# A change to a kernel

A Trainium2 kernel in raw Bass. Each change is traced through the code before it is run; then its result is given, and at the end why.

## The inputs

From the reference program:

~~~python
kernel_name = 'mk_gnn_preln_d2_gnn_r8_59b4fa'
~~~

The reference program's inputs, by name, type and shape:

~~~text
x: float32 [6250, 128]
src: int32 [106250]
dst: int32 [106250]
edge_type_16: int32 [106250]
L0_gnn_W1: float32 [128, 128]
L0_gnn_b1: float32 [128]
L0_gnn_W2: float32 [128, 128]
L0_gnn_b2: float32 [128]
L1_gnn_edge_emb_W: float32 [16, 32]
L1_gnn_msg_W: float32 [128, 160]
L1_gnn_msg_b: float32 [128]
L1_gnn_upd_W: float32 [128, 128]
L1_gnn_upd_b: float32 [128]
L1_gnn_ln_g: float32 [128]
L1_gnn_ln_b: float32 [128]
~~~

## The kernel

This version passes the check below. Parts that the changes do not touch are left out, as marked.

~~~python
import concourse.bass as bass
from concourse import mybir
from contextlib import ExitStack
P = 128
C = 8
GE = C * P
GROUPS_STEP = 4
STEPS_MAIN = 13
BLOCK_C = GROUPS_STEP * C
GROUPS = 2 * STEPS_MAIN * GROUPS_STEP
def gnn_program(nc, N, x, src, dst, first_dst, etype_cols, etype, W1T, b1, W2T, b2, embT, msgWT, msg_b,
                updWT, upd_b, ln_g, ln_b, out):
# ... lines 13 to 19 left out
    F = x.shape[1]
    TILES = x.shape[0] // P
    SPILL = 3
    BUCKETS = TILES + SPILL
    ETD, TYPES = embT.shape
    LAYERS = 3
    B = STEPS_MAIN
    FIRST_GROUP = B * GROUPS_STEP
    BLOCK_COLS = (B + 1) * BLOCK_C
    WIN_G, WIN_B = P, 2 * P
    WINDOWS = TILES + 1
    COLS = WINDOWS * P + P
    UNITS = []
    while sum(map(len, UNITS)) < BUCKETS:
        at = sum(map(len, UNITS))
        UNITS.append(range(at, at + (7 if len(UNITS) < 4 else 6)))
    U, J = len(UNITS), 7
    R = 13
    assert sum(map(len, UNITS)) == BUCKETS == 4 * R and U % 2 == 0
    assert N + WIN_G <= COLS and N - 1 + WIN_B <= COLS
# ... lines 40 to 45 left out
    with ctx:
        def sb(name, shape, dt=fp32):
            return ctx.enter_context(nc.sbuf_tensor(name, shape, dt))
        def sem(name):
            return ctx.enter_context(nc.semaphore(name))
        def sems(name, n):
            return [sem(f"{name}{k}") for k in range(n)]
        tab = [nc.dram_tensor(f"table{k}", (TILES * P, F if k == 2 else K3 * F), fp32 if k == 2 else bf16,
                              kind="Internal").ap() for k in range(LAYERS)]
        tab_v = [t.rearrange("(t p) f -> p t f", p=P) for t in tab]
        src_tab = nc.dram_tensor("src_tab", (B + 1, BUCKETS, P), bf16, kind="Internal").ap()
        type_tab = nc.dram_tensor("type_tab", (B + 1, BUCKETS, P), bf16, kind="Internal").ap()
# ... lines 58 to 69 left out
        slot_dst = sb("slot_dst", [P, (B + 1) * BUCKETS])
        far_max = sb("far_max", [P, 1])
        far_one = sb("far_one", [P, 1])
        flag = sb("flag", [1, 1], i32)
        far_w = sb("far_w", [P, C])
        fb_idx_cols = sb("fb_idx_cols", [P, C], i32)
# ... lines 76 to 81 stand in the diff
        type_no = sb("type_no", [K3 * TYPES, 1])
        third = sb("third", [K3 * TYPES, 1])
        masks = sb("masks", [K3 * TYPES, K3])
# ... lines 85 to 89 left out
        w1 = sb("w1", [P, F])
        w2 = sb("w2", [P, F])
        wm = sb("wm", [P, F])
        wt = sb("wt", [ETD, F])
        wu = sb("wu", [P, F])
        emb = sb("emb", [ETD, K3, TYPES])
        rows_b = sb("rows_b", [1, 4, F])
        g_all = sb("g_all", [P, F])
        b_all = sb("b_all", [P, F])
        type_f = sb("type_f", [K3 * TYPES, 2, F])
        type_p = sb("type_p", [K3 * TYPES, K3, F], bf16)
        type_rows = sb("type_rows", [K3 * TYPES, F], bf16)
        idx = [sb(f"idx{s}", [P, C], i32) for s in range(2)]
        rows = [sb(f"rows{s}", [P, C, K3 * F], bf16) for s in range(2)]
        rows_f = [r[:, :, :].rearrange("p c f -> p (c f)")[:, 0:2 * GE].bitcast(fp32).rearrange("p (c f) -> p c f", f=F)
# ... lines 105 to 108 left out
        src_in = [sb(f"src_in{s}", [P, J * P], bf16) for s in range(2)]
        src_hot = [sb(f"src_hot{s}", [P, J * P], bf16) for s in range(2)]
# ... lines 111 to 113 left out
        xres = x_or_cnt[:, 0:TILES * F].rearrange("p (t f) -> p t f", f=F)
        htab = sb("htab", [P, TILES, K3 * F], bf16)
# ... lines 116 to 130 left out
        def carver(region):
            at = [0]
            def take(shape, dt=fp32, size=4):
                a, at[0] = carve(region, at[0], shape, dt, size)
                return a
            return take
        region_a = sb("region_a", [P, 6300])
# ... lines 138 to 144 stand in the diff
        rslot = [take([P, n, F]) for _, n in HALVES]
        oslot = [take([P, n, F]) for _, n in HALVES]
        has_in = [take([1, n * P]) for _, n in HALVES]
        rinv = [take([P, n * P]) for _, n in HALVES]
        region_b = sb("region_b", [P, 7500])
        take = carver(region_b)
        BC, T = BLOCK_C, TILES
        in_tile = take([P, T, BC], fp16, 2)
        seen = take([P, T, BC], fp16, 2)
        prod = take([P, T, BC], fp16, 2)
        scan_mask = take([P, T, BC], fp16, 2)
        coded = take([P, 2 * BUCKETS, BC], fp16, 2)
        slot_hot = take([P, BC, P], fp16, 2)
        code_i = take([P, 3 * BUCKETS], i32)
        code_f = take([P, 2, BUCKETS])
        code_T = take([BUCKETS, 2 * P], bf16, 2)
        sort_small = take([P, 4, BC])
        split_codes = [take([P, 2, BC], fp16, 2) for _ in range(2)]
        take = carver(region_b)
        types_in = [take([K3 * TYPES, GE], i32) for _ in range(2)]
        types_hot = [take([K3 * TYPES, GE], bf16, 2) for _ in range(2)]
        btypes_in = [take([K3 * TYPES, J * P], bf16, 2) for _ in range(2)]
        btypes_hot = [take([K3 * TYPES, J * P], bf16, 2) for _ in range(2)]
        tile_cols = sb("tile_cols", [P, T], fp16)
        banks = ctx.enter_context(nc.psum_tensor("banks", [P, 8, 512], fp32))
        sum_ps = [banks[:, 0, 2 * s * P:(2 * s + 1) * P] for s in range(2)]
        cnt_ps = [banks[:, 0, (2 * s + 1) * P:(2 * s + 2) * P] for s in range(2)]
        bsum_ps = banks[:, 2, 0:WIN_B]
        bcnt_ps = banks[:, 1, 0:WIN_B]
        before_ps = banks[:, 3, 0:T]
# ... lines 175 to 182 stand in the diff
        edges_in = sem("edges_in")
        x_in = sem("x_in")
        weights_in = sem("weights_in")
# ... lines 186 to 197 left out
        types_hot_ready = sems("types_hot_ready", 4)
        types_done = sems("types_done", 4)
        pre_ready = sems("pre_ready", 4)
        msgs_ready = sems("msgs_ready", 4)
        added = sems("added", 5)
        counted = sems("counted", 5)
        src_loaded = sems("src_loaded", U)
        src_hot_ready = sem("src_hot_ready")
        dst_hot_ready = sem("dst_hot_ready")
        unit_picked = sem("unit_picked")
# ... lines 208 to 217 stand in the diff
        table_done = sem("table_done")
        code_f_ready = sem("code_f_ready")
        code_T_done = sem("code_T_done")
# ... lines 221 to 227 left out
        fb_pre = sem("fb_pre")
# ... lines 229 to 249 left out
        scaled = sems("scaled", 2)
        out_ready = sems("out_ready", 2)
        stored = sems("stored", 2)
# ... lines 253 to 259 stand in the diff
            if peel:
                step(0, True)
            with eng.Fori(1 if peel else 0, n) as i:
# ... lines 263 to 279 left out
        class Count:
            def __init__(self, eng, layer, b, first, own=()):
                self.eng, self.layer, self.b, self.first = eng, layer, b, first
                self.K = b + layer * B
                self.have = {}
                self.none = first and layer == 0
                if not first:
                    for times, plus in [(1, 0), (1, 1)] + [(U, k) for k in range(-1, U + 1)] + list(own):
                        self(times, plus)
            def __call__(self, times, plus):
                if self.first:
                    return times * self.K + plus
                if (times, plus) not in self.have:
                    self.have[times, plus] = self.eng.snap(self.eng.to_reg(self.K * times + plus))
                return self.have[times, plus]
            def unit(self, u, last_step=False, since=0):
                return self(U, u + 1 - (U if last_step else 0) - since * B * U)
            def bucket(self, t):
                return self(BUCKETS // R, t // R + 1)
            def here(self, times=1):
                return self(times, times)
            def before(self, times=1):
                return self(times, 0)
# ... lines 303 to 305 left out
        def nodes(i, h):
            t0, n = HALVES[h]
# ... lines 308 to 313 stand in the diff
        def _(sp):
            sp.dma_start(src_all[:, 0:GROUPS * C], src).then_inc(edges_in, 16)
# ... lines 316 to 320 left out
            for to, w in ((w1, W1T), (w2, W2T), (wm, msgWT[0:F, :]), (wt, msgWT[F:F + ETD, :]), (wu, updWT)):
                sp.dma_start(to[:, :], w).then_inc(weights_in, 16)
            for k in range(K3):
                sp.dma_start(emb[:, k, :], embT).then_inc(weights_in, 16)
            for k, b in enumerate((b1, b2, msg_b, upd_b)):
# ... lines 326 to 328 left out
            def store_codes(b, n):
                sp.wait_ge(code_T_ready, n)
                for k, to in enumerate((src_tab, type_tab)):
                    sp.dma_start(to[bass.ds(b, 1), :, :].rearrange("a t s -> (a t) s"), code_T[:, k * P:(k + 1) * P])\
                        .then_inc(code_T_stored, 16)
            def load_types(to, g, done):
                sp.dma_start(to, etype[bass.ds(g, 1), :, :].rearrange("a r e -> (a r) e")).then_inc(done, 16)
            def store_table(layer):
                def step(i, first):
# ... lines 338 to 341 left out
                    for h, (_, n) in enumerate(HALVES):
# ... lines 343 to 346 left out
            def load_rinv(layer):
                for h in range(2):
                    sp.wait_ge(rinv_stored[h], 16 * STEPS)
                sp.wait_ge(added[4], (layer + 1) * B)
                def step(i, first):
                    for h, (_, n) in enumerate(HALVES):
# ... lines 353 to 357 left out
            for layer in range(LAYERS):
# ... lines 359 to 365 left out
                def step(b, first):
                    c = Count(sp, layer, b, first, [(32, 32)] if layer == 0 else [])
                    for u in range(U):
                        if layer == 0:
                            sp.wait_ge(code_T_stored, c(32, 32))
                        if not (c.none and u < 2):
                            sp.wait_ge(src_hot_ready, c.unit(u - 2))
                        slots = len(UNITS[u]) * P
                        flat = lambda t: t[bass.ds(b, 1), UNITS[u][0]:UNITS[u][-1] + 1, :].rearrange("a t s -> a (t s)")\
# ... lines 375 to 379 left out
                        if layer == 2 and u % 2 == 0:
                            gi = u // 2
                            if gi > 1 or not first:
                                sp.wait_ge(types_hot_ready[(gi + 2) % 4], b if gi < 2 else b + 1)
# ... lines 384 to 386 left out
                loop(sp, B, step, peel=layer != 1)
            sp.wait_ge(far_known, 1)
            with sp.If(sp.value_load(flag[0:1, 0:1], min_val=0, max_val=P) > 0):
                sp.wait_ge(added[4], LAYERS * B)
# ... lines 391 to 403 left out
            sp.wait_ge(code_T_stored, 32 * (B + 1))
        @block.gpsimd
        def _(pool):
            def iota(to, pattern, base, mult):
                nc.gpsimd.iota(to, pattern, base=base, channel_multiplier=mult,
                               allow_small_or_imprecise_dtypes=True).then_inc(consts, 1)
# ... lines 410 to 415 stand in the diff
            iota(part_i[:, 0:1], [[0, 1]], 0, 1)
            nc.gpsimd.memset(ones_b[:, :], 1.0).then_inc(consts, 1)
# ... lines 418 to 426 left out
            def second_parts(layer):
                def step(i, first):
                    for h in range(2):
                        pool.wait_ge(rest_h[h], i + (layer * STEPS + 1))
                        nc.gpsimd.tensor_copy(htab[:, tiles(i, h), part(1)], rslot[h]).then_inc(second_h[h], 1)
# ... lines 432 to 435 left out
            def gather(layer, to, cols, done):
                for c in range(C):
                    nc.gpsimd.indirect_dma_start(
                        out=to[:, c, :], out_offset=None, in_=tab[layer],
                        in_offset=bass.IndirectOffsetOnAxis(ap=cols[:, c:c + 1], axis=0)).then_inc(done, 16)
            second_parts(0)
            for layer in range(LAYERS):
                to = rows_f if layer == 2 else rows
                def step(b, first):
                    c = Count(pool, layer, b, first)
                    for gi in range(GROUPS_STEP):
                        table_complete(layer)
                        pool.wait_ge(idx_ready[gi], c.here())
                        if not (c.none and gi < 2):
                            pool.wait_ge(summed[(gi + 2) % 4], c.before() if gi < 2 else c.here())
                        gather(layer, to[gi % 2], idx[gi % 2], gathered[gi])
                loop(pool, B, step, peel=layer == 0)
# ... lines 453 to 455 left out
                with pool.If(far_n > 0):
                    def fb_step(g, first):
# ... lines 458 to 460 left out
                        gather(layer, to[0], fb_idx_cols, fb_gathered)
# ... lines 462 to 464 left out
            def residual(i, first):
                for h in range(2):
                    pool.wait_ge(scaled[h], i + 1)
                    nc.gpsimd.tensor_tensor(oslot[h], oslot[h], xres[:, tiles(i, h), :], ALU.add).then_inc(out_ready[h], 1)
            loop(pool, STEPS, residual)
        @block.scalar
        def _(act):
            def normalise(i, h, to, func, inp, k):
                t0, n = HALVES[h]
                for j in range(n):
                    t = bass.ds(i * STEP + (t0 + j), 1)
                    last = nc.scalar.activation(to[h][:, j:j + 1, :], inp(j, t), func,
                                                bias=nmr[k][:, t], scale=rstd[k][:, t])
                return last
# ... lines 479 to 482 left out
            def first_parts(i, h, layer, what, value):
                what.then_inc(h_ready[h], 1)
                act.wait_ge(h_ready[h], i * 2 + (layer * 2 * STEPS + 1))
                nc.scalar.activation(htab[:, tiles(i, h), part(0)], value[h], ACT.Copy).then_inc(h_ready[h], 1)
            x_tiles = lambda j, t: xres[:, t, :]
            act.wait_ge(consts, CONSTS)
            make_std(1)
            def first_rows(i, first):
                for h in range(2):
                    if not first:
                        act.wait_ge(rest_h[h], i)
                    first_parts(i, h, 0, normalise(i, h, hslot, ACT.Relu, x_tiles, 0), hslot)
# ... lines 495 to 501 stand in the diff
                            for j, t in enumerate(UNITS[u]):
                                act.wait_ge(pick_done[t % R], c.bucket(t))
                                nc.scalar.activation(picked[u % 2][:, j, :], pick_ps[t % 4], ACT.Copy)\
# ... lines 505 to 519 stand in the diff
                if layer == 2:
                    act.wait_ge(far_known, 1)
                    with act.If(act.value_load(flag[0:1, 0:1], min_val=0, max_val=P) > 0):
                        def fb_step(g, first):
                            act.wait_ge(fb_pre, g + 1)
                            nc.scalar.activation(rows_f[0], rows_f[0], ACT.Relu).then_inc(fb_msgs, 1)
                        loop(act, GROUPS, fb_step)
                def layer0_rows(i, first):
                    for h in range(2):
                        act.wait_ge(post_done[h], i + 1)
                        act.wait_ge(rest_h[h], i + STEPS)
                        first_parts(i, h, 1, nc.scalar.activation(hslot[h], post_ps[h][:, 0:HALVES[h][1], :], ACT.Relu),
                                    hslot)
                def layer1_rows(i, first):
                    for h in range(2):
                        if not first:
                            act.wait_ge(tr_done[h], i)
                        normalise(i, h, hslot, ACT.Relu, x_tiles, 1).then_inc(z_ready[h], 1)
                    for h in range(2):
# ... lines 539 to 542 left out
                        first_parts(i, h, 2, nc.scalar.activation(oslot[h], post_ps[h][:, 0:HALVES[h][1], :], ACT.Copy),
# ... lines 544 to 549 left out
            act.wait_ge(added[4], LAYERS * B)
            def input_again(i, first):
                for h in range(2):
                    if not first:
                        act.wait_ge(post_read[h], i + STEPS)
                    normalise(i, h, hslot, ACT.Relu, x_tiles, 1).then_inc(h_ready[h], 1)
# ... lines 556 to 564 left out
        def _(pe):
            def mm(to, left, right, start=True, stop=True):
                return nc.tensor.matmul(to, left, right, start=start, stop=stop)
            pe.wait_ge(weights_in, WEIGHT_LOADS)
            pe.wait_ge(consts, CONSTS)
            mm(setup_ps[0:K3 * TYPES, 0:F], emb[:, :, :].rearrange("e k t -> e (k t)"), wt[:, :]).then_inc(setup_done, 1)
            def window_sum(layer, s):
                for c in range(C):
                    if layer == 2:
                        last = mm(sum_ps[s], rows_f[s][:, c, :], hot[s][:, c, :], c == 0, c == C - 1)
                        continue
                    for k in range(K3):
                        last = mm(sum_ps[s], rows[s][:, c, part(k)], hot_b[s][:, c, :],
                                  (c, k) == (0, 0), (c, k) == (C - 1, K3 - 1))
                return last
            def window_count(s):
                for c in range(C):
# ... lines 582 to 588 stand in the diff
                for c in range(BLOCK_C):
                    last = mm(before_ps, below[:, :], in_tile[:, :, c], c == 0, c == BLOCK_C - 1)
                last.then_inc(before_done, 1)
            def sort_table(n):
                pe.wait_ge(coded_ready, n)
                for c in range(BLOCK_C):
                    last = mm(table_ps, slot_hot[:, c, :], coded[:, :, c], c == 0, c == BLOCK_C - 1)
                last.then_inc(table_done, 1)
            def sort_turn(n, before):
                pe.wait_ge(consts, CONSTS)
                pe.wait_ge(code_f_ready, n)
                if before is not None:
                    pe.wait_ge(code_T_ready, before)
                for k in range(2):
                    last = nc.tensor.transpose(code_T_ps[:, k * P:(k + 1) * P], code_f[:, k, :], ident[:, :])
                last.then_inc(code_T_done, 1)
            def pick(layer, c, u, j):
                t, slots = UNITS[u][j], slice(j * P, (j + 1) * P)
                left = src_hot[u % 2][:, slots]
# ... lines 608 to 620 stand in the diff
                for k in range(K3):
                    last = mm(bsum_ps, picked[u % 2][:, j, part(k)], right, begin and k == 0, end and k == K3 - 1)
                return last
# ... lines 624 to 627 left out
            for layer in range(LAYERS):
                def unit(c, u):
                    if u < U:
                        pe.wait_ge(src_hot_ready, c.unit(u))
                    if u > 0:
                        pe.wait_ge(dst_hot_ready, c.unit(u - 1))
                    if u == 1 and not c.none:
# ... lines 635 to 647 stand in the diff
                        return
                    for j in range(J):
                        if u < U and j < len(UNITS[u]):
                            t = UNITS[u][j]
                            if t >= 4 or not c.none:
                                pe.wait_ge(pick_read[(t - 4) % R], c.bucket(t - 4))
                            pick(layer, c, u, j).then_inc(pick_done[t % R], 1)
                        if u > 0 and j < len(UNITS[u - 1]):
                            t = UNITS[u - 1][j]
                            pe.wait_ge(pick_read[t % R], c.bucket(t))
                            last = slot_sum(layer, u - 1, j)
                    if u > 0:
                        last.then_inc(unit_summed, 1)
                def step(b, first):
# ... lines 662 to 677 stand in the diff
                        if layer == 0 and u == 3:
                            sort_table(SORT_N(c))
                        if layer == 0 and u == 4:
                            sort_turn(SORT_N(c), c(1, 1))
                        if gi is None:
                            continue
                        pe.wait_ge(hot_ready[gi], c.here())
                        if not (c.none and gi < 2):
                            seen_at = c.before() if gi < 2 else c.here()
                            pe.wait_ge(added[(gi + 2) % 4], seen_at)
                            if layer == 0:
                                pe.wait_ge(counted[(gi + 2) % 4], seen_at)
                        if layer == 0:
                            window_count(gi % 2)
                        if layer == 2:
                            pe.wait_ge(msgs_ready[gi], b + 1)
                        else:
                            pe.wait_ge(gathered[gi], c.here(16 * C))
                        window_sum(layer, gi % 2).then_inc(summed[gi], 1)
                    unit(c, U)
# ... lines 698 to 701 left out
                loop(pe, B, step, peel=layer != 1)
                if layer == 0:
                    pe.wait_ge(far_ready, 1)
                    mm(setup_ps[0:1, F:F + 1], far_one[:, 0:1], ones[:, 0:1]).then_inc(setup_done, 1)
                    pe.wait_ge(far_known, 1)
                    far_n = pe.value_load(flag[0:1, 0:1], min_val=0, max_val=P)
                with pe.If(far_n > 0):
                    def fb_group(g, first):
                        if layer == 2:
                            pe.wait_ge(fb_types_hot, g + 1)
                            type_rows_of_group(0).then_inc(fb_types_done, 1)
# ... lines 713 to 723 left out
                def node_products(h, left, weight, bias, bias_left):
                    for j in range(HALVES[h][1]):
                        at = slice(j * P, (j + 1) * P)
                        mm(post_ps[h][:, j, :], left[h][:, at], weight[:, :], True, False)
                        last = mm(post_ps[h][:, j, :], bias_left(h, at), rows_b[0:1, bias, :], False, True)
                    return last
# ... lines 730 to 742 left out
                if layer == 1:
                    def source_part(i, first):
                        for h, (_, n) in enumerate(HALVES):
# ... lines 746 to 748 left out
                            for j in range(n):
                                last = nc.tensor.transpose(tr_ps[h][:, j * P:(j + 1) * P], hslot[h][:, j, :], ident[:, :])
                            last.then_inc(tr_done[h], 1)
# ... lines 752 to 758 left out
        def _(dve):
# ... lines 760 to 765 left out
            def tile_stats(source, i, h):
                t0, n = HALVES[h]
                for j in range(n):
                    t = bass.ds(i * STEP + (t0 + j), 1)
                    last = V.bn_stats(stats[:, t, :], source[:, t, :])
                return last
            def mean_and_var():
# ... lines 773 to 781 left out
                V.scalar_tensor_tensor(out=var[:, :], in0=var[:, :], scalar=1.0 / F, in1=std[:, :],
                                       op0=ALU.mult, op1=ALU.add).then_inc(stats_ready, 1)
# ... lines 784 to 788 left out
            def later_parts(i, layer, value, before=lambda i: None):
                n = i + layer * STEPS
                for h in range(2):
                    dve.wait_ge(h_ready[h], i * 2 + (layer * 2 * STEPS + 2))
                    V.tensor_tensor(rslot[h], value[h], htab[:, tiles(i, h), part(0)], ALU.subtract).then_inc(rest_h[h], 1)
# ... lines 794 to 838 left out
            def sort_codes(b, n):
# ... lines 840 to 850 left out
                steps.done(V.scalar_tensor_tensor(out=slot, in0=spill, scalar=float(-P), in1=rank,
                                                  op0=ALU.mult, op1=ALU.add))
                steps.wait()
                own = dve.value_load(first_tile[0:1, bass.ds(b * GROUPS_STEP, 1)], min_val=0, max_val=TILES - SPILL)
                for k in range(2):
                    for at, m, code, tiles_of in ((k * BUCKETS, T, split_codes[0], in_tile),
                                                  (k * BUCKETS + T, SPILL, split_codes[1], in_tile[:, bass.ds(own, SPILL), :])):
# ... lines 858 to 861 left out
            def sort_slots(b, n):
                dve.wait_ge(table_done, n)
                M = BUCKETS
# ... lines 865 to 869 left out
            def sort_turned(b, n, stored_before):
                dve.wait_ge(code_T_done, n)
                if stored_before is not None:
# ... lines 873 to 875 left out
            dve.wait_ge(consts, CONSTS)
# ... lines 877 to 895 left out
            product = setup_ps[0:K3 * TYPES, 0:F]
            chained(lambda: V.tensor_copy(type_p[:, 0, :], product),
                    lambda: V.tensor_tensor(type_f[:, 0, :], product, type_p[:, 0, :], ALU.subtract),
                    lambda: V.tensor_copy(type_p[:, 1, :], type_f[:, 0, :]),
                    lambda: V.tensor_tensor(type_p[:, 2, :], type_f[:, 0, :], type_p[:, 1, :], ALU.subtract),
                    lambda: V.tensor_scalar(type_f[:, 0, :], type_p[:, 0, :], masks[:, 0:1], None, ALU.mult),
                    lambda: V.scalar_tensor_tensor(out=type_f[:, 1, :], in0=type_p[:, 1, :], scalar=masks[:, 1:2],
                                                   in1=type_f[:, 0, :], op0=ALU.mult, op1=ALU.add))
            V.scalar_tensor_tensor(out=type_rows[:, :], in0=type_p[:, 2, :], scalar=masks[:, 2:3], in1=type_f[:, 1, :],
                                   op0=ALU.mult, op1=ALU.add).then_inc(type_rows_ready, 1)
# ... lines 906 to 909 left out
            def make_hot(layer, s, cols):
                to = hot[s][:, :, :] if layer == 2 else hot_b[s]
                return V.tensor_tensor(to, (columns if layer == 2 else columns_b)[:, :].unsqueeze(1).broadcast_to([P, C, P]),
# ... lines 913 to 918 stand in the diff
                    if layer > 0:
                        dve.wait_ge(mean_ready[h], layer * 2 * STEPS)
                chained(lambda: V.memset(agg[:, :], 0.0))
# ... lines 922 to 928 stand in the diff
                        if layer == 2 and not (first and u < 2):
                            dve.wait_ge(unit_picked, c.unit(u - 2, since=2))
                        elif layer < 2 and not (c.none and u < 2):
                            t = UNITS[u - 2][-1] - (0 if u >= 2 else BUCKETS)
                            dve.wait_ge(pick_done[t % R], c.bucket(t))
# ... lines 934 to 936 left out
                        V.tensor_scalar(src_hot[s][:, 0:m * P], src_in[s][:, 0:m * P], part_no[:, 0:1], None, ALU.is_equal)\
                            .then_inc(src_hot_ready, 1)
# ... lines 939 to 946 stand in the diff
                        base = dve.value_load(base_all[0:1, bass.ds(at, 1)], min_val=0, max_val=N)
                        before = c.before() if n == 0 else c.here()
                        window = bass.ds(base, size)
                        if not (c.none and n == 0):
                            dve.wait_ge(added[n - 1], before)
                        V.tensor_tensor(agg[:, window], agg[:, window], ps, ALU.add).then_inc(added[n], 1)
                        if layer == 0:
                            if not (c.none and n == 0):
                                dve.wait_ge(counted[n - 1], before)
                            V.tensor_tensor(cnt[:, window], cnt[:, window], cps, ALU.add).then_inc(counted[n], 1)
                    def group_hot(gi):
                        g = b * GROUPS_STEP + (FIRST_GROUP + gi)
                        if not (c.none and gi < 2):
                            dve.wait_ge(summed[(gi + 2) % 4], c.before() if gi < 2 else c.here())
                        make_hot(layer, gi % 2, rel[:, bass.ds(g * C, C)]).then_inc(hot_ready[gi], 1)
                        if layer == 2:
                            dve.wait_ge(types_loaded[gi], b * 16 + 16)
                            if gi > 1 or not first:
                                dve.wait_ge(types_done[(gi + 2) % 4], b if gi < 2 else b + 1)
                            make_types_hot(gi % 2).then_inc(types_hot_ready[gi], 1)
                    def group_rows(gi):
                        g = b * GROUPS_STEP + (FIRST_GROUP + gi)
                        dve.wait_ge(gathered[gi], c.here(16 * C))
                        V.tensor_copy(idx[gi % 2][:, :], src_all[:, bass.ds((g + 2) * C, C)])\
# ... lines 971 to 1001 stand in the diff
                                sort_tiles(b + 1, n)
                            elif u == 1:
                                sort_ranks(b + 1, n)
                            elif u == 2:
                                sort_codes(b + 1, n)
                            elif u == 3:
# ... lines 1008 to 1017 stand in the diff
                if layer == 0:
                    steps.loop(B, SORT_STEPS, main, peel=True)
                else:
                    loop(dve, B, main, peel=layer != 1)
                dve.wait_ge(added[4], (layer + 1) * B)
                dve.wait_ge(counted[4], B)
                if layer == 0:
                    mask = region_b[:, 0:GROUPS * C]
                    spare = region_b[:, GROUPS * C:GROUPS * C + B * BC]
                    halves = ((slice(0, B * BC), WIN_B), (slice(B * BC, GROUPS * C), WIN_G))
# ... lines 1028 to 1036 left out
                    chained(lambda: V.scalar_tensor_tensor(out=far[:, at], in0=rank1[:, at], scalar=float(2 * P),
                                                           in1=far[:, at], op0=ALU.is_gt, op1=ALU.max),
                            lambda: V.tensor_tensor(own, in_block(tile_no).rearrange("p (g c) -> p g c", c=C),
                                                    first_tile[:, 0:B * GROUPS_STEP].unsqueeze(2)
                                                    .broadcast_to([P, B * GROUPS_STEP, C]), ALU.subtract),
# ... lines 1042 to 1047 left out
                            lambda: V.scalar_tensor_tensor(out=mask, in0=dst_all[:, :], scalar=1.0, in1=far[:, :],
                                                           op0=ALU.add, op1=ALU.mult),
                            lambda: V.tensor_single_scalar(far[:, :], mask, -1.0, op=ALU.add),
# ... lines 1051 to 1053 left out
                    V.tensor_copy(flag[0:1, 0:1], setup_ps[0:1, F:F + 1]).then_inc(far_known, 1)
                    dve.wait_ge(far_known, 1)
                    far_n = dve.value_load(flag[0:1, 0:1], min_val=0, max_val=P)
                with dve.If(far_n > 0):
                    ADDS = 3 * WINDOWS + 1
                    def fb_group(g, first):
                        V.tensor_copy(fb_idx_cols[:, :], src_all[:, bass.ds(g * C, C)]).then_inc(fb_idx, 1)
                        if layer == 2:
                            dve.wait_ge(fb_types_in, g * 16 + 16)
                            make_types_hot(0).then_inc(fb_types_hot, 1)
# ... lines 1064 to 1070 stand in the diff
                            dve.wait_ge(fb_added, g * ADDS + w * 3 + (layer * ADDS * GROUPS + 1))
                            make_hot(layer, 0, far_w[:, :]).then_inc(fb_hot, 1)
                            dve.wait_ge(fb_hot, at)
                            V.tensor_single_scalar(far_w[:, :], far_w[:, :], float(-P), op=ALU.add).then_inc(fb_added, 1)
                            dve.wait_ge(fb_summed, at)
                            window = bass.ds(w * P, P)
                            V.tensor_tensor(agg[:, window], agg[:, window], sum_ps[0], ALU.add).then_inc(fb_added, 1)
                            if layer == 0:
                                V.tensor_tensor(cnt[:, window], cnt[:, window], cnt_ps[0], ALU.add).then_inc(fb_added, 1)
# ... lines 1080 to 1084 left out
                def post(i, first):
                    for h, (_, n) in enumerate(HALVES):
# ... lines 1087 to 1107 left out
                    to = xres if layer == 1 else hres
                    dve.wait_ge(x_in, 32)
                    for h, (_, n) in enumerate(HALVES):
# ... lines 1111 to 1113 left out
                        V.tensor_tensor(to[:, tiles(i, h), :], post_ps[h][:, 0:n, :],
                                        xres[:, tiles(i, h), :] if layer == 1 else hslot[h], ALU.add).then_inc(post_read[h], 1)
                        dve.wait_ge(post_read[h], i + ((layer - 1) * STEPS + 1))
                        steps.done(tile_stats(to, i, h))
# ... lines 1118 to 1123 left out
                if layer == 1:
                    def transposed(i, first):
                        for h, (_, n) in enumerate(HALVES):
# ... lines 1127 to 1132 left out
                else:
                    def scale(i, first):
                        for h, (_, n) in enumerate(HALVES):
# ... lines 1136 to 1143 left out
def kernel(**inputs):
# ... lines 1145 to 1149 left out
    N, F = a["x"].shape
# ... lines 1151 to 1182 left out
~~~

## The check

Each version is built for the chip and then run in the instruction-level simulator with its race detector on. The run must end, and the outputs must be finite and agree with the reference within bounds. A version can fail by a data race, a semaphore race, a deadlock, NaN or inf, wrong values, a read of memory that it has not written, or a refusal by the build. The simulator fills memory that was never written with NaN and refuses most reads of bytes that still belong to an earlier tile.

## Change 1, to the kernel above

~~~diff
--- before.py
+++ after.py
@@ -76,6 +76,7 @@
         columns = sb("columns", [P, P])
         columns_b = sb("columns_b", [P, P], bf16)
         columns1_b = sb("columns1_b", [P, WIN_B], bf16)
+        columns1 = sb("columns1", [P, WIN_B])
         columns1_h = sb("columns1_h", [P, P], fp16)
         part_no = sb("part_no", [P, 1])
         part_i = sb("part_i", [K3 * TYPES, 2], i32)
@@ -138,7 +139,9 @@
         take = carver(region_a)
         dst_hot = [take([P, J, WIN_B], bf16, 2) for _ in range(2)]
         picked = [take([P, J, K3 * F], bf16, 2) for _ in range(2)]
-        rest = take([P, J, F])
+        take = carver(region_a)
+        dst_hot_f = [take([P, J, WIN_B]) for _ in range(2)]
+        messages = [take([P, J, F]) for _ in range(2)]
         take = carver(region_a)
         mean_T = [take([P, n * P]) for _, n in HALVES]
         hslot = [take([P, n, F]) for _, n in HALVES]
@@ -175,8 +178,8 @@
         table_ps = banks[:, 3, 64:64 + 2 * BUCKETS]
         code_T_ps = banks[0:BUCKETS, 3, 256:512]
         pick_ps = [banks[:, 4 + k, 0:K3 * F] for k in range(4)]
-        type_ps = banks[:, 4:6, :].rearrange("p b (c f) -> p (b c) f", f=F)
-        pick3_ps = [banks[:, 6 + h, :].rearrange("p (t f) -> p t f", f=F) for h in range(2)]
+        type_ps = banks[:, 0:4, :].rearrange("p (a b) f -> p a b f", b=2)[:, :, 1, :]
+        message_ps = [banks[:, 4 + 2 * s:6 + 2 * s, :].rearrange("p b (t f) -> p (b t) f", f=F) for s in range(2)]
         post_ps = [banks[:, 4 + h, :].rearrange("p (t f) -> p t f", f=F) for h in range(2)]
         tr_ps = [banks[:, 6 + h, :] for h in range(2)]
         setup_ps = banks[:, 7, :]
@@ -208,10 +211,7 @@
         unit_summed = sem("unit_summed")
         pick_done = sems("pick_done", R)
         pick_read = sems("pick_read", R)
-        first_ready = sem("first_ready")
-        rest_ready = sem("rest_ready")
-        second_ready = sem("second_ready")
-        third_ready = sem("third_ready")
+        messages_ready = sem("messages_ready")
         in_tile_ready = sem("in_tile_ready")
         before_done = sem("before_done")
         coded_ready = sem("coded_ready")
@@ -253,7 +253,7 @@
         out_stored = sems("out_stored", 2)
         EDGE_LOADS = 5 * 16
         WEIGHT_LOADS = 14 * 16
-        CONSTS = 12
+        CONSTS = 13
         FB_ALL = GROUPS * WINDOWS
         block = ctx.enter_context(nc.Block())
         def loop(eng, n, step, peel=False):
@@ -308,6 +308,7 @@
             return bass.ds(i * (STEP * P) + t0 * P, n * P)
         part = lambda k: slice(k * F, (k + 1) * F)
         GROUP_AFTER = (1, 3, 5, 7)
+        GROUP_TYPES = (0, 2, 4, 6)
         SORT_N = lambda c: c(1, 2)
         hres = htab[:, :, 0:2 * F].bitcast(fp32)
         @block.sync
@@ -410,6 +411,7 @@
             iota(columns[:, :], [[1, P]], 0, 0)
             iota(columns_b[:, :], [[1, P]], 0, 0)
             iota(columns1_b[:, :], [[1, WIN_B]], 1, 0)
+            iota(columns1[:, :], [[1, WIN_B]], 1, 0)
             iota(columns1_h[:, :], [[1, P]], 1, 0)
             iota(tile_cols[:, :], [[1, T]], 0, 0)
             iota(part_no[:, :], [[0, 1]], 0, 1)
@@ -495,7 +497,7 @@
             loop(act, STEPS, first_rows, peel=True)
             for layer in range(LAYERS):
                 def step(b, first):
-                    c = Count(act, layer, b, first, [(U, k - 2 * B * U) for k in range(U + 1)] if layer == 2
+                    c = Count(act, layer, b, first, [(U, k - 2 * B * U) for k in range(-1, U + 1)] if layer == 2
                               else [(BUCKETS // R, k) for k in range(BUCKETS // R + 1)])
                     for u in range(U):
                         if layer < 2:
@@ -505,15 +507,13 @@
                                     .then_inc(pick_read[t % R], 1)
                             continue
                         act.wait_ge(unit_picked, c.unit(u, since=2))
+                        if not (first and u < 2):
+                            act.wait_ge(unit_summed, c.unit(u - 2))
                         m = len(UNITS[u])
-                        for h, (j0, j1) in enumerate(((0, 4), (4, m))):
-                            last = nc.scalar.activation(picked[u % 2][:, j0:j1, part(0)], pick3_ps[h][:, 0:j1 - j0, :],
-                                                        ACT.Relu)
-                        last.then_inc(first_ready, 1)
-                        act.wait_ge(rest_ready, c.unit(u, since=2))
-                        nc.scalar.activation(picked[u % 2][:, 0:m, part(1)], rest[:, 0:m, :], ACT.Copy).then_inc(second_ready, 1)
-                        if u in GROUP_AFTER:
-                            gi = GROUP_AFTER.index(u)
+                        nc.scalar.activation(messages[u % 2][:, 0:m, :], message_ps[u % 2][:, 0:m, :], ACT.Relu)\
+                            .then_inc(messages_ready, 1)
+                        if u in GROUP_TYPES:
+                            gi = GROUP_TYPES.index(u)
                             act.wait_ge(pre_ready[gi], b + 1)
                             nc.scalar.activation(rows_f[gi % 2], rows_f[gi % 2], ACT.Relu).then_inc(msgs_ready[gi], 1)
                 loop(act, B, step, peel=layer != 1)
@@ -582,7 +582,7 @@
                     mm(cnt_ps[s], ones_b[:, :], hot_b[s][:, c, :], c == 0, c == C - 1)
             def type_rows_of_group(s):
                 for c in range(C):
-                    last = mm(type_ps[:, c, :], types_hot[s][:, c * P:(c + 1) * P], type_rows[:, :])
+                    last = mm(type_ps[:, c // 4, c % 4 * F:(c % 4 + 1) * F], types_hot[s][:, c * P:(c + 1) * P], type_rows[:, :])
                 return last
             def sort_before(n):
                 pe.wait_ge(in_tile_ready, n)
@@ -608,13 +608,15 @@
                 tile = t if t < TILES else bass.ds(c.first_tile + (t - TILES), 1)
                 if layer < 2:
                     return mm(pick_ps[t % 4], left, htab[:, tile, :])
-                to = pick3_ps[j // 4][:, j % 4, :]
+                to = message_ps[u % 2][:, j, :]
                 for k in range(K3):
                     mm(to, left, htab[:, tile, part(k)], k == 0, False)
                 return mm(to, btypes_hot[u % 2][:, slots], type_rows[:, :], False, True)
             def slot_sum(layer, u, j):
                 t = UNITS[u][j]
                 begin, end = t == 0, t == BUCKETS - 1
+                if layer == 2:
+                    return mm(bsum_ps, messages[u % 2][:, j, :], dst_hot_f[u % 2][:, j, :], begin, end)
                 right = dst_hot[u % 2][:, j, :]
                 if layer == 0:
                     mm(bcnt_ps, ones_b[:, :], right, begin, end)
@@ -635,13 +637,13 @@
                         pe.wait_ge(added[4], c.before())
                     if layer == 2:
                         if u < U:
-                            if not (c.first and u == 0):
-                                pe.wait_ge(rest_ready, c.unit(u - 1, since=2))
+                            if not (c.first and u < 2):
+                                pe.wait_ge(messages_ready, c.unit(u - 2, since=2))
                             for j in range(len(UNITS[u])):
                                 last = pick(layer, c, u, j)
                             last.then_inc(unit_picked, 1)
                         if u > 0:
-                            pe.wait_ge(third_ready, c.unit(u - 1, since=2))
+                            pe.wait_ge(messages_ready, c.unit(u - 1, since=2))
                             for j in range(len(UNITS[u - 1])):
                                 last = slot_sum(layer, u - 1, j)
                             last.then_inc(unit_summed, 1)
@@ -662,16 +664,17 @@
                     c = Count(pe, layer, b, first, [
                         [(1, 2), (16 * C, 16 * C)] + [(BUCKETS // R, k) for k in range(BUCKETS // R + 1)],
                         [(16 * C, 16 * C)] + [(BUCKETS // R, k) for k in range(BUCKETS // R + 1)],
-                                                     [(U, k - 2 * B * U) for k in range(U + 1)]][layer])
+                        [(U, k - 2 * B * U) for k in range(-1, U + 1)]][layer])
                     c.first_tile = pe.value_load(first_tile[0:1, bass.ds(b * GROUPS_STEP, 1)], min_val=0,
                                                  max_val=TILES - SPILL)
                     for u in range(U):
                         gi = GROUP_AFTER.index(u) if u in GROUP_AFTER else None
-                        if layer == 2 and gi is not None:
-                            pe.wait_ge(types_hot_ready[gi], b + 1)
-                            if gi > 0 or not first:
-                                pe.wait_ge(pre_ready[(gi - 1) % 4], b if gi == 0 else b + 1)
-                            type_rows_of_group(gi % 2).then_inc(types_done[gi], 1)
+                        if layer == 2 and u in GROUP_TYPES:
+                            gt = GROUP_TYPES.index(u)
+                            pe.wait_ge(types_hot_ready[gt], b + 1)
+                            if gt > 0 or not first:
+                                pe.wait_ge(pre_ready[(gt - 1) % 4], b if gt == 0 else b + 1)
+                            type_rows_of_group(gt % 2).then_inc(types_done[gt], 1)
                         unit(c, u)
                         if layer == 0 and u == 1:
                             sort_before(SORT_N(c))
@@ -913,6 +916,7 @@
                                        cols.unsqueeze(2).broadcast_to([P, C, P]), ALU.is_equal)
             def make_types_hot(s):
                 return V.tensor_scalar(types_hot[s], types_in[s], type_no[:, 0:1], None, ALU.is_equal)
+            in_banks = lambda s: rows_f[s].rearrange("p (a c) f -> p a (c f)", a=2)
             far_n = None
             for layer in range(LAYERS):
                 for h in range(2):
@@ -922,7 +926,8 @@
                 def main(b, first):
                     c = Count(dve, layer, b, first, [(16, 16), (16 * C, 16 * C)] + [
                         [(1, 2), (32, 32)] + [(BUCKETS // R, k) for k in range(BUCKETS // R + 1)],
-                        [(BUCKETS // R, k) for k in range(BUCKETS // R + 1)], [(32, 32 - 2 * B * 16)] + [(U, k - 2 * B * U) for k in range(-1, U + 1)]][layer])
+                        [(BUCKETS // R, k) for k in range(BUCKETS // R + 1)],
+                        [(32, 32 - 2 * B * 16)] + [(U, k - 2 * B * U) for k in range(-1, U + 1)]][layer])
                     def source_hot(u):
                         dve.wait_ge(src_loaded[u], c.here(16) if layer < 2 else c(32, 32 - 2 * B * 16))
                         s, m = u % 2, len(UNITS[u])
@@ -939,8 +944,9 @@
                     def destination_hot(u):
                         if not (c.none and u < 2):
                             dve.wait_ge(unit_summed, c.unit(u - 2))
+                        to, numbers = (dst_hot_f, columns1) if layer == 2 else (dst_hot, columns1_b)
                         for j, t in enumerate(UNITS[u]):
-                            last = V.tensor_scalar(dst_hot[u % 2][:, j, :], columns1_b[:, :],
+                            last = V.tensor_scalar(to[u % 2][:, j, :], numbers[:, :],
                                                    slot_dst[:, bass.ds(b * BUCKETS + t, 1)], None, ALU.is_equal)
                         last.then_inc(dst_hot_ready, 1)
                     def window_add(n, at, size, ps, cps):
@@ -971,31 +977,18 @@
                             .then_inc(idx_ready[(gi + 2) % 4], 1)
                         if layer == 2:
                             dve.wait_ge(types_done[gi], b + 1)
-                            V.tensor_tensor(rows_f[gi % 2], type_ps, rows_f[gi % 2], ALU.add).then_inc(pre_ready[gi], 1)
+                            V.tensor_tensor(in_banks(gi % 2), type_ps, in_banks(gi % 2), ALU.add).then_inc(pre_ready[gi], 1)
                     def group_add(gi):
                         dve.wait_ge(summed[gi], c.here())
                         window_add(gi, b * GROUPS_STEP + (FIRST_GROUP + gi), WIN_G, sum_ps[gi % 2], cnt_ps[gi % 2])
+                    hot_at, add_at = (GROUP_TYPES, GROUP_AFTER) if layer == 2 else (GROUP_AFTER, GROUP_AFTER)
                     source_hot(0)
                     for u in range(U):
-                        if u in GROUP_AFTER:
-                            group_hot(GROUP_AFTER.index(u))
                         if u + 1 < U:
                             source_hot(u + 1)
-                        if layer == 2:
-                            dve.wait_ge(first_ready, c.unit(u, since=2))
-                            if not (first and u == 0):
-                                dve.wait_ge(third_ready, c.unit(u - 1, since=2))
-                            m = len(UNITS[u])
-                            for h, (j0, j1) in enumerate(((0, 4), (4, m))):
-                                last = V.scalar_tensor_tensor(out=rest[:, j0:j1, :], in0=pick3_ps[h][:, 0:j1 - j0, :],
-                                                              scalar=0.0, in1=picked[u % 2][:, j0:j1, part(0)],
-                                                              op0=ALU.max, op1=ALU.subtract)
-                            last.then_inc(rest_ready, 1)
+                        if u in hot_at:
+                            group_hot(hot_at.index(u))
                         destination_hot(u)
-                        if layer == 2:
-                            dve.wait_ge(second_ready, c.unit(u, since=2))
-                            V.tensor_tensor(picked[u % 2][:, 0:m, part(2)], rest[:, 0:m, :], picked[u % 2][:, 0:m, part(1)],
-                                            ALU.subtract).then_inc(third_ready, 1)
                         if layer == 0:
                             n = SORT_N(c)
                             if u == 0:
@@ -1008,10 +1001,10 @@
                                 sort_slots(b + 1, n)
                             elif u == 4:
                                 sort_turned(b + 1, n, c(32, 32))
-                        if u in GROUP_AFTER:
-                            group_rows(GROUP_AFTER.index(u))
-                        if u - 1 in GROUP_AFTER:
-                            group_add(GROUP_AFTER.index(u - 1))
+                        if u in hot_at:
+                            group_rows(hot_at.index(u))
+                        if u - 1 in add_at:
+                            group_add(add_at.index(u - 1))
                     group_add(3)
                     dve.wait_ge(unit_summed, c.unit(U - 1))
                     window_add(4, b * GROUPS_STEP, WIN_B, bsum_ps, bcnt_ps)
@@ -1064,7 +1057,7 @@
                         dve.wait_ge(fb_gathered, g * (16 * C) + 16 * C * (layer * GROUPS + 1))
                         if layer == 2:
                             dve.wait_ge(fb_types_done, g + 1)
-                            V.tensor_tensor(rows_f[0], type_ps, rows_f[0], ALU.add).then_inc(fb_pre, 1)
+                            V.tensor_tensor(in_banks(0), type_ps, in_banks(0), ALU.add).then_inc(fb_pre, 1)
                         V.tensor_copy(far_w[:, :], far[:, bass.ds(g * C, C)]).then_inc(fb_added, 1)
                         def fb_window(w, first):
                             at = g * WINDOWS + w + (layer * FB_ALL + 1)
~~~

### Trace

1. Hunks in order.
- `columns1`: a new [P,256] fp32 constant, 1 KiB per partition.
- `dst_hot_f` and `messages`: a fresh carve of `region_a`; `rest` goes.
- `type_ps`: moves to banks 1 and 3. `message_ps[s]`: banks 4-5 and 6-7.
- Four semaphores become `messages_ready`. `CONSTS` becomes 13. `GROUP_TYPES` = (0,2,4,6).
- Pool: one more iota.
- ACT layer 2: one Relu per unit, with group messages at even u.
- PE: `type_rows_of_group`, `pick`, `slot_sum`, the unit waits, and type rows at even u.
- DVE: `in_banks`, `destination_hot`, `hot_at`/`add_at`, and `fb_group`.

2. Constants. The new `iota(columns1[:, :], [[1, WIN_B]], 1, 0)` goes through the helper that does `.then_inc(consts, 1)`, so 12 becomes 13. PE and DVE wait for `CONSTS` before use. The space total cannot be formed; growth is 1 KiB.

3. Carve. `dst_hot_f` takes 2*7*256 = 3584 words and `messages` 2*7*128 = 1792, so 5376 of 6300. The third carve gives mean_T 0-896, hslot to 1792, rslot to 2688, oslot to 3584, has_in to 4480 and rinv to 5376, taking HALVES as 4+3 tiles (as the 49 tiles and bank-sized `post_ps` suggest). So `dst_hot_f[1]` covers rslot and oslot, and `messages` covers has_in and rinv.

4. Does DVE write `dst_hot_f[1]` while someone still reads rslot or oslot? The first write is at u=1 of layer 2. DVE has by then run `group_rows(0)` at u=0, which waits `gathered[0]`, and the pool gathers only after `table_complete(layer)`. A table store that reads oslot would be covered by that. The body of `table_complete` is left out. The last ACT read of `post_ps` precedes `h_ready`, which DVE awaits in `later_parts`. ACT writes `messages` after `unit_picked`, downstream of DVE's `src_hot_ready`, so DVE's use of rinv is past. At the end, `input_again` overwrites hslot after `added[4]` reaches LAYERS*B, by which time every slot sum is done.

5. Shapes. `type_ps` is [P,2,512]; c//4 picks bank 1 or 3, and c%4*128 the columns. `in_banks` splits 8 rows as 2 by 4, the same map. One PSUM input and one SBUF input is legal for VectorE. In layer 2 nothing else uses banks 1 and 3: `bcnt_ps` and the sort tables are layer 0 only. `message_ps` has 8 tiles of 128 columns over two banks, with four picks per tile closed before the next tile starts, so clearing bits harms nothing.

6. Counts, U=8. `c.unit(u, since=2)` gives 8b+u+1, and ACT increments `messages_ready` eight times a step. At b=0, u=2 PE waits for 1; at b=1, u=0 it waits for 7. For u=0 the snapped offset is -1-2BU, and `range(-1, U + 1)` now contains it on PE and ACT. ACT's `unit_summed` wait uses -1, which is in the default list. Units 0 and 1 of the first step wait for nothing, but layer 1's reads of banks 4-7 come before DVE's layer 2 `src_hot_ready`.

7. Deadlock? Take u=2. DVE makes src_hot(3), which needs unit_picked(1), then hot(1) and dst_hot(2), which needs unit_summed(0) from PE unit 1. It then needs types_done[1], which PE issues at u=2 after finishing u=1. PE u=1 needs hot_ready[0] and msgs_ready[0]; both come from DVE and ACT at u=0. At u=6 the same pattern holds: PE u=5 needs msgs_ready[2] from u=4 and added[0] from DVE u=2. At u=0 of a later step, `summed[2]` and `types_done[2]` belong to the step before. No cycle appears.

8. Bank 0. `sum_ps[0]` and `sum_ps[1]` both lie in `banks[:, 0, ...]`. Is DVE's read of one ordered against PE's write of the other? Before the change, DVE ran `group_add(gi)` at u=2gi+2 and `group_hot(gi+1)` at u=2gi+3. PE's wait on `hot_ready[gi+1]` therefore placed `window_sum(gi+1)` after the read of group gi.

9. In layer 2, `hot_at` is now (0,2,4,6) while `add_at` is (1,3,5,7). At DVE u=2 the order is source_hot(3), group_hot(1), destination_hot(2), group_rows(1), then `group_add(0)`, which reads bank 0 columns 0-127. PE's `window_sum(1)` at u=3 writes bank 0 columns 256-383. Its waits, one by one:
- `hot_ready[1]`: group_hot(1), before the add.
- `added[3]` at `c.before()`: the previous step.
- `msgs_ready[1]`: from ACT, after `pre_ready[1]`, which group_rows(1) sets, before the add.
- `src_hot_ready` for unit 3: source_hot(3), before the add.
- `dst_hot_ready` for unit 2: before the add.
- `messages_ready` for units 1 and 2: ACT waits on PE's `unit_picked` and `unit_summed` only.

None of them lies at or after `added[0]`. The read and the write are unordered.

10. Could something else close it? PE at u=4 waits `pre_ready[1]`, again before the add. Its first wait on `added[0]` is at u=5, for group 2, too late for the write at u=3. The same gap opens for groups 2 and 3 at u=5 and u=7. Group 0 of the next step is safe, since `group_add(3)` precedes the next `group_hot(0)`. The bytes are disjoint, so values stay right if the accesses miss each other in time. The Trainium skill's PSUM page says a TensorE write with a VectorE access in one bank and quadrant collides even at disjoint columns, and that the guard belongs on the bank.

11. How likely is overlap in time? After types_done[1], PE still has units 2 and 3 to pick and sum, while DVE reaches `group_add(0)` directly after group_rows(1). On a usual schedule the read comes first, but no semaphore says so. A detector that judges by ordering reports it.

12. The fallback path: `type_ps` in banks 1 and 3 no longer shares anything with `sum_ps[0]`, and the add uses `in_banks(0)`. Its handshake lines are partly left out. The fp32 slot sum has both operands fp32 and 256 columns, inside one bank.

13. Weighing. Counts, carve, banks 1 and 3, banks 4-7 and progress all close. The one open fault is bank 0: moving `group_hot` and `group_rows` ahead of `group_add` in layer 2 leaves no edge from DVE's read of `sum_ps[gi%2]` to PE's `window_sum(gi+1)`. The forecast is a reported PSUM bank conflict in layer 2. The remaining doubt is whether an ordering gap at disjoint columns is flagged without overlap in time.

Verdict before the run: it fails with a data race (chance of passing: 36 in 100).

### Result

The version failed with a data race.

~~~text
PsumBankConflict: PSUM bank conflict (core 0): PE WRITE(banks) and the earlier DVE READ(banks) both use PSUM bank 0, partitions 0-31, and nothing orders them: the earlier instruction is DVE instruction #2681 and engine PE is only synchronized with DVE instructions through #2680.
Prior Instruction I-8833 : DVE TensorTensor out=[dt.float32@agg_set:R[DVE_tmp_8836][[6528, 128], [1, 128]]] in=[dt.float32@agg_set:R[DVE_tmp_8836][[6528, 128], [1, 128]], dt.float32@banks_set:[[4096, 128], [1, 128]]] op=AluOpType.add  update:S[added0]++1
Current Instruction I-5320 :  PE Matmult wait:S[msgs_ready1]>=1 out=[dt.float32@banks_set+256:[[4096, 128], [1, 128]]] in=[dt.float32@hot1_set:[[1024, 128], [1, 128]], dt.float32@rows1_set:[[1536, 128], [1, 128]]] start_tensor_calc=True stop_tensor_calc=False tile_size=(128, 128) tile_position=(0, 0) 
~~~

## Trying a fix

Steps 8 and 9 found this fault: the DVE add of group 0 into `agg`, #2681 with `added0`, reads bank 0, while the PE matmul waiting for `msgs_ready1` knows DVE only through #2680. Layer 2 needs a PE wait on `added[gi - 1]` before `window_sum`, for groups 1, 2 and 3.

~~~diff
--- before.py
+++ after.py
@@ -686,4 +686,6 @@
                             continue
                         pe.wait_ge(hot_ready[gi], c.here())
+                        if layer == 2 and gi > 0:
+                            pe.wait_ge(added[gi - 1], c.here())
                         if not (c.none and gi < 2):
                             seen_at = c.before() if gi < 2 else c.here()
~~~

PE now starts group `gi` only after DVE has read group `gi - 1` from bank 0. The awaited add stands at DVE u=2gi and needs PE units only up to u=2gi and type rows issued at u=2gi, both before the new wait, so no cycle forms. Group 0 keeps its edge through `hot_ready[0]`. `c.here()` is already snapped, and no space changes. The remaining risk is a hidden fault in the reused regions or a left-out handshake. Chance of passing: 84 in 100.

The patched version passed the check.

The run confirms that the PE wait on `added[gi - 1]` orders layer 2's bank 0 accesses; the patched version was not run on a chip. This cures the fault; the overlap that it rules out, of a group's matmuls with the preceding group's add, is the one that the bank rule forbids. In layer 2, issuing `group_add(gi - 1)` before `group_hot(gi)` on DVE is another place to mend, untried.

## Why change 1 failed

The rule is the one on the Trainium skill's PSUM page: guard PSUM by bank and quadrant, not by address. By that page, overlap on a chip raises `PSUM_COLLISION` and corrupts reads even at disjoint columns. Whether this pair overlaps in time there was not run. Before the change, DVE's program order, the add ahead of the next `group_hot`, made `hot_ready` carry the edge.

The trace in hindsight. Steps 8 to 10 decided it and hold. Recounted, 5376 words of 6300, `8b+u+1`, and the waits for 1 at b=0, u=2 and for 7 at b=1, u=0 hold too. Step 12's "no longer" is wrong: before the change `type_ps` lay in banks 4-5 and `sum_ps[0]` in bank 0, so they shared no bank then either. Step 3 assumed HALVES as 4+3; step 4 rested on the omitted `table_complete`, and step 12 on partly omitted handshakes. Step 11's timing was a guess, and in PE's calls of `unit` at u=2 and u=3 the units picked are 2 and 3 while the units summed are 1 and 2. The result settles step 13's doubt: the check reports an ordering gap at disjoint columns. The patched version passed, so no second fault showed behind this one.

To carry over. When a change moves one engine's signal ahead of its PSUM read, check that each later TensorE write to the same bank and quadrant is still ordered after that read, for instance by a wait on the read's own signal or on that of a later compute instruction of the same engine, even if the columns are disjoint.
